# A change to a kernel

A Trainium2 kernel in raw Bass. Each change is traced through the code before it is run; then its result is given, and at the end why.

## The inputs

From the reference program:

~~~python
kernel_name = 'mk_conv_attn_hybrid_d2_conv_nchw128_r2_8d187c'
~~~

The reference program's inputs, by name, type and shape:

~~~text
x: float32 [4, 64, 32, 32]
L0_conv_gamma: float32 [64]
L0_conv_beta: float32 [64]
L0_conv_W_in: float32 [256, 64]
L0_conv_conv_w: float32 [128, 1, 4]
L0_conv_conv_b: float32 [128]
L0_conv_W_x: float32 [36, 128]
L0_conv_W_dt: float32 [128, 4]
L0_conv_b_dt: float32 [128]
L0_conv_A_log: float32 [128, 16]
L0_conv_D_skip: float32 [128]
L0_conv_W_out: float32 [64, 128]
L0_conv_W_p: float32 [64, 64]
L0_conv_b_p: float32 [64]
L0_conv_s1: float32 [1]
L0_conv_s2: float32 [1]
L1_attn_Wq: float32 [64, 64]
L1_attn_Wk: float32 [64, 64]
L1_attn_Wv: float32 [64, 64]
L1_ffn_ffn_w1: float32 [33, 19, 64, 256]
L1_ffn_ffn_b1: float32 [33, 19, 256]
L1_ffn_ffn_w2: float32 [33, 19, 256, 64]
L1_ffn_ffn_b2: float32 [33, 19, 64]
L1_ffn_wq: float32 [33, 19, 64, 64]
L1_ffn_wk: float32 [33, 19, 64, 64]
L1_ffn_wv: float32 [33, 19, 64, 64]
L1_ffn_wo: float32 [33, 19, 64, 64]
L1_ffn_attn_mask: bool [33, 19]
L1_ffn_ffn_mask: bool [33, 19]
~~~

## The kernel

This version passes the check below. Parts that the changes do not touch are left out, as marked.

~~~python
import concourse.bass as bass
from concourse import mybir
from contextlib import ExitStack
FP32 = mybir.dt.float32
BF16 = mybir.dt.bfloat16
I32 = mybir.dt.int32
U32 = mybir.dt.uint32
U8 = mybir.dt.uint8
ALU = mybir.AluOpType
ACT = mybir.ActivationFunctionType
AX = mybir.AxisListType
B, C, L = 4, 64, 1024
DI, NS, DR = 128, 16, 4
NSEQ = 2 * B
NSTEP, NOPS, HID = 33, 19, 256
XW = L + 4
HALF = 512
T2C = 2 * L
VW = 66
EPS = 1e-5
SCALE = float(C) ** -0.5
IDN, PAIR, CEN, MEAN, CAUS, SELV, IOTA, PERM = 0, 128, 256, 384, 512, 640, 672, 744
CONSTW = PERM + C
MASKW = -(-NSTEP * NOPS // 4)
def atleast(eng, sem, value):
    if not isinstance(value, int) or value > 0:
        eng.wait_ge(sem, value)
# ... lines 28 to 30 left out
def build_scan(nc, w, inp, scr):
    ctx = ExitStack()
    with ctx:
        def sb(name, shape, dt=FP32):
            return ctx.enter_context(nc.sbuf_tensor(name, shape, dt))
        def ps(name, shape):
            return ctx.enter_context(nc.psum_tensor(name, shape, FP32))
        def sem(name):
            return ctx.enter_context(nc.semaphore(name))
        POOLED = (1, 3, 6, 8, 10, 12, 14)
        NP = len(POOLED)
        NHH, NHC, NCC, NDA, NDB, LAG = 4, 3, 4, 3, 2, 3
        LAST, UNITS, SKIP_AT = NSEQ - 1, NS * NSEQ, 8
        u2 = [sb(f"u2_{i}", [DI, L]) for i in range(2)]
        gate = sb("gate", [DI, L])
        dt = [sb(f"dt_{i}", [DI, L]) for i in range(2)]
        dtu = [sb(f"dtu_{i}", [DI, L]) for i in range(2)]
        yg = [sb(f"yg_{i}", [DI, L]) for i in range(2)]
# ... lines 49 to 56 stand in the diff
        dbu = [sb(f"dbu_{i}", [DI, L]) for i in range(NDB if NP else 0)]
        th = sb("th", [DI, L])
        ex, rl = sb("ex", [DI, L]), sb("rl", [DI, L])
        pb = [ps(f"pb_{i}", [DI, L]) for i in range(2)]
        px = [ps(f"px_{h}", [128, HALF]) for h in range(2)]
        py = ps("py", [DI, L])
# ... lines 63 to 65 left out
        px_full = [sem(f"px_full{h}") for h in range(2)]
        px_free = [sem(f"px_free{h}") for h in range(2)]
        x_act, u_done, hi_done, mid_done, lo_done, bcf_done = (
# ... lines 69 to 75 left out
        ident, xs = w["cst"][:, IDN:IDN + 128], w["xs"]
        def half(h):
            return slice(h * HALF, (h + 1) * HALF)
        def pooled(u):
            return u % NS in POOLED
        def pool_count(u):
            return NP * (u // NS) + sum(1 for n in POOLED if n < u % NS)
        def own_count(u):
            return u - pool_count(u)
# ... lines 85 to 103 stand in the diff
            return freed_gate(min(2 * b + 2, LAST)) + 1
# ... lines 105 to 125 stand in the diff
        x_in = [sem(f"x_in{p}") for p in range(2)]
        scaled, turned, turn_out, s_spread, vec_used = sem("scaled"), sem("turned"), sem("turn_out"), sem("s_spread"), sem("vec_used")
        a_exp, stats_done, aggr_done, pair_done, gn_chain = (
# ... lines 129 to 136 stand in the diff
            return ((s % 2) * B + s // 2) * XW
        block = ctx.enter_context(nc.Block())
# ... lines 139 to 168 stand in the diff
            nc.tensor.matmul(px[h][:, :], w["wdt"][:, :], u2[s % 2][:, half(h)], start=True, stop=False,
                             skip_group_check=True).then_inc(px_full[h], 1)
        def pe_dt_add(pe, s, h):
            pe.wait_ge(ln_done, 2 * s + h + 1)
            nc.tensor.matmul(px[h][:, :], ident, ex[:, half(h)], start=False, stop=False, skip_group_check=True)
            nc.tensor.matmul(px[h][:, :], ident, rl[:, half(h)], start=False, stop=True,
                             skip_group_check=True).then_inc(px_full[h], 1)
# ... lines 176 to 182 stand in the diff
            q, n = divmod(u, NS)
            if n == 0:
                pe.wait_ge(lo_done, 2 * q + 2)
            atleast(pe, scan_done, u - 1)
            for h in range(2):
                last = nc.tensor.matmul(pb[u % 2][:, half(h)], w["sel"][:, n, :], bc3[q % 2][:, half(h)], start=True, stop=True)
# ... lines 189 to 200 left out
        def pe_out_early(pe, b, h):
            pe.wait_ge(px_free[h], freed_out(b))
            for s in range(2):
                at = (s * B + b) * XW + 3 + h * HALF
                nc.tensor.matmul(px[h][:, :], w["skip"][:, s, :], xs[0:C, at:at + HALF], start=(s == 0), stop=False)
        def pe_out_late(pe, b, h):
            pe.wait_ge(y_free, 2 * (2 * b + 1) + h + 1)
# ... lines 208 to 240 stand in the diff
        def pe_dev(pe, p, h):
            pe.wait_ge(z0_done, 2 * p + h + 1)
            nc.tensor.matmul(dev_at[p][h], cst[:, CEN:CEN + 128], z0[p][:, half(h)], start=True, stop=True).then_inc(dev_done, 1)
        def pe_var(pe, p, h):
            pe.wait_ge(sq_done, 2 * p + h + 1)
# ... lines 246 to 268 stand in the diff
        def pe_wp(pe):
            pe.wait_ge(wpg_done, 1)
            pe.wait_ge(late_out, len(late))
            nc.tensor.matmul(late_at(0), cst[:, CEN:CEN + 128], wpg, start=True, stop=True)
            nc.tensor.matmul(pb[0][:, 128:129], wpT, w["bet"][:, :], start=True, stop=True).then_inc(wp_full, 1)
        @block.tensor
# ... lines 275 to 318 stand in the diff
            for u in range(UNITS):
                q, n = divmod(u, NS)
# ... lines 321 to 351 left out
        def act_x(act, s, h):
            act.wait_ge(px_full[h], full(s, X))
# ... lines 354 to 372 stand in the diff
            nc.scalar.activation(rl[:, half(h)], px[h][:, :], ACT.Relu, bias=w["bdt"][:, :]).then_inc(d_read, 1)
        def act_one(act, s, h):
            act.wait_ge(d_read, 2 * s + h + 1)
            nc.scalar.activation(ex[:, half(h)], ex[:, half(h)], ACT.Exp, scale=-1.0).then_inc(e_done, 1)
            act.wait_ge(e_done, 2 * s + h + 1)
            nc.scalar.activation(px[h][:, :], ex[:, half(h)], ACT.Identity, bias=w["mone"][:, :], scale=-1.0).then_inc(one_done, 1)
        def act_ln(act, s, h):
            act.wait_ge(lost_done, 2 * s + h + 1)
            nc.scalar.activation(px[h][:, :], px[h][:, :], ACT.Ln, scale=-1.0).then_inc(ln_done, 1)
        def act_dt_out(act, s, h):
            act.wait_ge(px_full[h], full(s, ADD))
            atleast(act, scan_done, NS * (s - 1))
            nc.scalar.activation(dt[s % 2][:, half(h)], px[h][:, :], ACT.Copy).then_inc(dt_done, 1)
        def act_gate(act, q, h):
            act.wait_ge(px_full[h], full_gate(q))
            nc.scalar.activation(th[:, half(h)], px[h][:, :], ACT.Tanh, scale=0.5).then_inc(g_act, 1)
        def act_exp(act, u):
            if u >= UNITS:
                return
            q, n = divmod(u, NS)
            if n == 0:
                act.wait_ge(dt_done, 2 * q + 2)
            if pooled(u):
                atleast(act, scan_done, u - 1)
                to = pb[u % 2]
            else:
                k = own_count(u)
# ... lines 400 to 402 left out
                to = da[k % NDA]
# ... lines 404 to 411 left out
        def _(act):
            act.dma_start(cst[:, :], inp["consts"]).then_inc(cst_in, 16)
            for row in (0, 64, 96, 32):
                act.dma_start(nat[row:row + 32, NBC, :], inp["W_x"][DR:DR + 32, :]).then_inc(act_w_in, 16)
            act.dma_start(nat_x, inp["W_x"][0:DR, :]).then_inc(act_w_in, 16)
            act.dma_start(nat_dt, inp["W_dt"]).then_inc(act_w_in, 16)
            act.preload_act_table_set("natural_log_exp_and_others")
# ... lines 419 to 429 stand in the diff
            def inverse(p, h):
                act.wait_ge(var_done, 2 * p + h + 1)
# ... lines 432 to 452 stand in the diff
            act_exp(act, 0)
            for u in range(UNITS):
                q, n = divmod(u, NS)
# ... lines 456 to 479 left out
        def dve_u(dve, s, h):
            dve.wait_ge(x_act, 2 * s + h + 1)
            if s >= 2:
                dve.wait_ge(hc_used, 2 * (NS * (s - 2) + SKIP_AT) + 2)
            nc.vector.scalar_tensor_tensor(u2[s % 2][:, half(h)], th[:, half(h)], 1.0, px[h][:, :],
                                           ALU.add, ALU.mult).then_inc(u_done, 1)
            dve.wait_ge(u_done, 2 * s + h + 1)
            dve.sem_inc(px_free[h], 1)
        def dve_lost(dve, s, h):
            dve.wait_ge(one_done, 2 * s + h + 1)
            nc.vector.scalar_tensor_tensor(ex[:, half(h)], px[h][:, :], 1.0, ex[:, half(h)],
                                           ALU.add, ALU.add).then_inc(lost_done, 1)
        def dve_dtu(dve, s, h):
            dve.wait_ge(dt_done, 2 * s + h + 1)
            if s >= 2:
                dve.wait_ge(pooled_done, NP * (s - 1))
            nc.vector.tensor_tensor(dtu[s % 2][:, half(h)], px[h][:, :], u2[s % 2][:, half(h)], ALU.mult).then_inc(dtu_done, 1)
            dve.wait_ge(dtu_done, 2 * s + h + 1)
            dve.sem_inc(px_free[h], 1)
        def dve_gate(dve, q, h):
            dve.wait_ge(g_act, 2 * q + h + 1)
            nc.vector.scalar_tensor_tensor(gate[:, half(h)], th[:, half(h)], 1.0, px[h][:, :],
                                           ALU.add, ALU.mult).then_inc(px_free[h], 1)
        def dve_unit(dve, u):
# ... lines 504 to 517 left out
            nc.vector.tensor_tensor_scan(hh[u % NHH][:, :], decay[:, :], drive[:, :], 0.0,
                                         ALU.mult, ALU.add).then_inc(scan_done, 1)
        def dve_y(dve, q):
            for h in range(2):
                dve.wait_ge(hc_used, 2 * NS * (q + 1) - 1 + h)
                if q >= 2:
# ... lines 524 to 530 stand in the diff
            dve.wait_ge(x_in[p], 16)
            for h in range(2):
                nc.vector.bn_stats(stats[:, p, h, :], w["xst"][:, p * L + h * HALF:p * L + (h + 1) * HALF]).then_inc(stats_done, 1)
# ... lines 534 to 542 left out
        def dve_normed(dve, p, h):
            dve.wait_ge(grs_done, p + 1)
            dve.wait_ge(gn_chain, 3 * p + 3)
            at = p * L + h * HALF
            nc.vector.tensor_scalar(z0[p][:, half(h)], w["xst"][:, at:at + HALF], gm[:, p:p + 1], grs[:, p:p + 1],
# ... lines 548 to 561 stand in the diff
            if n == 0:
                dve.wait_ge(late_out, 1)
                nc.vector.tensor_scalar(wpg, wpT, w["gam"][:, :], None, ALU.mult).then_inc(wpg_done, 1)
        @block.vector
        def _(dve):
            dve.wait_ge(win_in, 16 * 2)
            for slot, lo, hi in ((NCA, 3, 2), (NCB, 1, 0)):
                for part, tap in ((0, lo), (1, hi)):
                    nc.vector.tensor_scalar(nat[:, slot, C * part:C * part + C], win[:, 0, :],
# ... lines 571 to 614 stand in the diff
                    dve_y(dve, q - 1)
# ... lines 616 to 626 left out
            dve_y(dve, LAST)
        def pool_hc(pool, u):
            pool.wait_ge(scan_done, u + 1)
            pool.wait_ge(c_in[u % NCC], 16 * (u // NCC + 1))
            atleast(pool, hc_used, 2 * (u - NHC + 1))
            nc.gpsimd.tensor_tensor(hc[u % NHC][:, :], hh[u % NHH][:, :], cc[u % NCC][:, :], ALU.mult).then_inc(hc_done, 1)
        def pool_drive(pool, u):
            if u >= UNITS or not pooled(u):
                return
            k, q = pool_count(u), u // NS
# ... lines 637 to 643 left out
        def _(pool):
# ... lines 645 to 650 left out
            for r in range(2):
                s = slice(C * r, C * r + C)
# ... lines 653 to 688 stand in the diff
                pool_drive(pool, u + 2)
# ... lines 690 to 704 left out
        def sp_b(sp, u):
# ... lines 706 to 710 left out
            atleast(sp, pooled_done, k - 1)
            sp.dma_start(bb[k % 2][:, :], scr[q % 2, n:n + 1, :].broadcast_to((128, L))).then_inc(bb_in[k % 2], 16)
# ... lines 713 to 733 stand in the diff
                    sp_scratch(sp, q + 1)
class Attention:
    GRP = T2C // 128
    def __init__(self, nc, ctx, w, causal):
        tag = "l1_" if causal else "ex_"
        def sb(name, shape):
            return ctx.enter_context(nc.sbuf_tensor(tag + name, shape, FP32))
        def ps(name, shape):
            return ctx.enter_context(nc.psum_tensor(tag + name, shape, FP32))
        def sem(name):
            return ctx.enter_context(nc.semaphore(tag + name))
# ... lines 745 to 757 left out
        self.turned, self.pts_dve, self.pts_act = sem("turned"), sem("pts_dve"), sem("pts_act")
# ... lines 759 to 761 left out
        for sem, count in counts:
            eng.sem_inc(sem, count)
    def prime_pe(self, pe):
        for sem, count in ((self.q_full, 4), (self.k_full, 4), (self.v_full, 4), (self.s_full, 2 * self.GRP),
                           (self.turned, 4 * self.GRP), (self.o_full, self.GRP)):
            pe.sem_inc(sem, count)
    def prime_act(self, act):
        for sem, count in ((self.q_out, 4), (self.v_act, 2), (self.p_done, 2 * self.GRP), (self.pts_act, 2 * self.GRP), (self.rb_out, self.GRP)):
            act.sem_inc(sem, count)
    def prime_dve(self, dve):
        for sem, count in ((self.k_out, 4), (self.v_dve, 2), (self.nm_done, 2 * self.GRP), (self.pts_dve, 2 * self.GRP),
                           (self.rc_done, self.GRP), (self.o_out, self.GRP)):
# ... lines 774 to 847 left out
                nc.tensor.matmul(self.s[r][:, plain:n], self.w["cst"][:, IDN:IDN + 128], self.w["cst"][:, CAUS:CAUS + 128],
                                 start=False, stop=True, skip_group_check=True).then_inc(self.s_full, 1)
    def pe_turn(self, pe, k, g, r):
        nc = self.nc
        pe.wait_ge(self.p_done, 2 * (self.GRP * k + g) + r + 1)
        if g == 0 and r == 0:
            pe.wait_ge(self.q_out, 4 * k + 4)
            pe.wait_ge(self.k_out, 4 * k + 4)
        for h, (a, m) in enumerate(self.halves(g)):
            if r == 0:
                before = self.halves_before(g - 1) + len(self.halves(g - 1)) if g else 0
                atleast(pe, self.pts_act, 2 * self.GRP * k + before)
            else:
                pe.wait_ge(self.pts_dve, self.evacs_done(k, g) + len(self.halves(g)))
            for j in range(a, a + m, 128):
                last = nc.tensor.transpose(self.pt[:, j:j + 128], self.p[g % 2][r][:, j:j + 128],
                                           self.w["cst"][:, IDN:IDN + 128])
            last.then_inc(self.turned, 1)
# ... lines 866 to 908 left out
    def dve_turned(self, dve, k, g):
        for h, (a, m) in enumerate(self.halves(g)):
            dve.wait_ge(self.turned, self.turns_done(k, g, 0) + h + 1)
            atleast(dve, self.o_full, self.GRP * k + g - 1)
            self.nc.vector.tensor_copy(self.pts[g % 2][0][:, a:a + m], self.pt[:, a:a + m]).then_inc(self.pts_dve, 1)
# ... lines 914 to 972 left out
        def sb(name, shape):
            return ctx.enter_context(nc.sbuf_tensor(name, shape, FP32))
        def sem(name):
            return ctx.enter_context(nc.semaphore(name))
        at = Attention(nc, ctx, w, causal=True)
        za, t1, zq = sb("za", [128, T2C]), sb("t1", [128, T2C]), sb("zq", [128, T2C])
        sq, sd = sb("lsq", [128, T2C]), sb("lsd", [128, T2C])
        xst, mask_in, code_chain = w["xst"], sem("mask_in"), sem("code_chain")
# ... lines 981 to 984 left out
        wp_full, t1_done, t2_done = sem("wp_full"), sem("t1_done"), sem("t2_done")
# ... lines 986 to 989 left out
        dev_at = [at.s[0][:, 0:HALF], at.s[0][:, HALF:L], at.ob[:, :], at.rb[:, :]]
        var_at = [at.s[1][:, 0:HALF], at.s[1][:, HALF:L], at.pt[:, 0:HALF], at.pt[:, HALF:L]]
        def pe_norm(pe, call, src, ready, after=None):
            for c in range(NCH):
                ready(pe, c)
                nc.tensor.matmul(dev_at[c], w["cst"][:, CEN:CEN + 128], src[:, col(c)],
                                 start=True, stop=True).then_inc(ln_dev, 1)
            for c in range(NCH):
                pe.wait_ge(ln_sq, NCH * call + c + 1)
                nc.tensor.matmul(var_at[c], w["cst"][:, MEAN:MEAN + 128], sq[:, col(c)],
                                 start=True, stop=True).then_inc(ln_var, 1)
# ... lines 1001 to 1044 left out
                    nc.tensor.matmul(dev_at[c], w["wp"][:, :], w["xm2"][:, col(c)], start=True, stop=True).then_inc(wp_full, 1)
# ... lines 1046 to 1063 left out
                nc.vector.scalar_tensor_tensor(t1[:, col(c)], za[:, col(c)], w["bp"][:, :], xst[:, col(c)],
                                               ALU.add, ALU.add).then_inc(t1_done, 1)
# ... lines 1066 to 1073 left out
def build_experts(nc, w, inp, out):
    ctx = ExitStack()
    with ctx:
        def sb(name, shape, dt=FP32):
            return ctx.enter_context(nc.sbuf_tensor(name, shape, dt))
        def sem(name):
            return ctx.enter_context(nc.semaphore(name))
        at = Attention(nc, ctx, w, causal=False)
# ... lines 1082 to 1100 left out
        def run(eng, attend, feed, select=None, end=None):
# ... lines 1102 to 1211 left out
                nc.tensor.transpose(at.ob[:, 0:128], h[:, 0:128], w["cst"][:, IDN:IDN + 128]).then_inc(row_full, 1)
# ... lines 1213 to 1234 left out
        def _(dve):
# ... lines 1236 to 1299 left out
def program(nc, inp, out):
    ctx = ExitStack()
    with ctx:
# ... lines 1303 to 1310 stand in the diff
            for name, shape in scan_only.items():
                w[name] = scans.enter_context(nc.sbuf_tensor("w_" + name, shape, FP32))
            w["sel"] = scans.enter_context(nc.sbuf_tensor("w_sel", [128, NS, 128], BF16))
# ... lines 1314 to 1320 stand in the diff
        w["code"] = ctx.enter_context(nc.sbuf_tensor("w_code", [1, 2 * NSTEP * NOPS + NOPS], FP32))
# ... lines 1322 to 1335 left out
    for part in (0, 64, 96):
# ... lines 1337 to 1339 left out
def kernel(**inputs):
# ... lines 1341 to 1351 left out
    for name, a in arrays.items():
        inp[name[3:]] = nc.dram_tensor(name, a.shape, mybir.dt.from_np(a.dtype), kind="ExternalInput").ap()
# ... lines 1354 to 1357 left out
~~~

## The check

Each version is built for the chip and then run in the instruction-level simulator with its race detector on. The run must end, and the outputs must be finite and agree with the reference within bounds. A version can fail by a data race, a semaphore race, a deadlock, NaN or inf, wrong values, a read of memory that it has not written, or a refusal by the build. The simulator fills memory that was never written with NaN and refuses most reads of bytes that still belong to an earlier tile.

## Change 1, to the kernel above

~~~diff
--- before.py
+++ after.py
@@ -49,8 +49,7 @@
         bc3 = [sb(f"bc3_{i}", [128, L], BF16) for i in range(2)]
         bcf = sb("bcf", [32, L])
         da = [sb(f"da_{i}", [DI, L]) for i in range(NDA)]
-        hh_all = sb("hh", [DI, NHH * L])
-        hh = [hh_all[:, i * L:(i + 1) * L] for i in range(NHH)]
+        hh = [sb(f"hh_{i}", [DI, L]) for i in range(NHH)]
         hc = [sb(f"hc_{i}", [DI, L]) for i in range(NHC)]
         cc = [sb(f"cc_{i}", [DI, L]) for i in range(NCC)]
         bb = [sb(f"bb_{i}", [DI, L]) for i in range(2 if NP else 0)]
@@ -85,19 +84,23 @@
         def outs_before(q):
             return max(0, (q - 1) // 2)
         X, BC, BHI, BMID, DT, ADD = range(1, 7)
-        FIRST = {X: 1, DT: 2, BC: 3, BHI: 4, BMID: 5, ADD: 6}
         def full(s, piece):
-            if s == 0 and piece in FIRST:
-                return FIRST[piece]
-            return 7 * s - (1 if s else 0) + (outs_before(s - 1) if s else 0) + piece
+            if s == 0:
+                return {X: 1, DT: 2, ADD: 3}[piece]
+            return 7 * s - 4 + outs_before(s - 1) + piece
         def bc_at(s, h):
             return px[h][:, :] if s else pb[1][:, h * HALF:(h + 1) * HALF]
+        def wait_bc(eng, s, h, piece):
+            if s:
+                eng.wait_ge(px_full[h], full(s, piece))
+            else:
+                eng.wait_ge(bc0_full[h], piece - X)
         def full_gate(q):
             return full(q + 1, 7) if q < LAST else full(q + 1, 1)
         def full_out(b):
             return full_gate(min(2 * b + 2, LAST)) + 1
         def freed(s, piece):
-            return 4 * s - (1 if s else 0) + (outs_before(s - 1) if s else 0) + piece
+            return 4 * s - (2 if s else 0) + (outs_before(s - 1) if s else 0) + piece
         def freed_gate(q):
             return freed(q + 1, 3) if q < LAST else freed(q + 1, 0)
         def freed_out(b):
@@ -105,21 +108,23 @@
         cst = w["cst"]
         nat = gate[:, :].rearrange("p (s c) -> p s c", c=128)
         NCA, NCB, NBC, NO, NP_, NQ, NK, NV = range(8)
+        nat2 = da[1][:, 0:512].rearrange("p (s c) -> p s c", c=128)
         win = yg[0][:, 0:2 * C].rearrange("p (j c) -> p j c", j=2)
         nat_x, nat_dt, conv_w, a_log = yg[0][0:DR, 128:256], yg[0][:, 256:260], yg[0][:, 260:264], yg[0][:, 264:280]
         vecs, svec = yg[0][0:6, 384:512], yg[0][0:2, 512:640]
         wdtT = yg[0][0:DR, 640:768]
         wpg, wpT = yg[0][:, 768:896], yg[0][:, 896:1024]
         sval = sb("sval", [2, 1])
-        a_in = sem("a_in")
+        mixed_done = sem("mixed_done")
+        a_in, bc0_full = sem("a_in"), [sem(f"bc0_full{h}") for h in range(2)]
         stats, mv = sb("stats", [128, 2, 2, 6]), sb("mv", [128, 2, 2])
         gm, gdev, grs = sb("gm", [128, 2]), sb("gdev", [128, 2]), sb("grs", [128, 2])
-        z0 = [dbu[p] for p in range(2)]
-        zn = [hh_all[:, 2 * p * L:2 * p * L + 1 + L] for p in range(2)]
+        z0, zn = [dbu[p] for p in range(2)], [hh[p] for p in range(2)]
         sq, sd = [dt[1], u2[1]], [dtu[1], yg[1]]
-        dev_at = [[pb[p][:, h * HALF:(h + 1) * HALF] for h in range(2)] for p in range(2)]
+        aff = [[hc[0], hc[1]], [hc[2], hh[3]]]
+        dev_at = [[t[:, h * HALF:(h + 1) * HALF] for h in range(2)] for t in (pb[0], py)]
         var_at = [[px[h][:, :] for h in range(2)], [pb[0][:, h * HALF:(h + 1) * HALF] for h in range(2)]]
-        pg = [pb[p][:, 0:2] for p in range(2)]
+        pg = [dev_at[p][0][:, 0:2] for p in range(2)]
         ones_set, pad_set, nat_set = sem("ones_set"), sem("pad_set"), sem("nat_set")
         cst_in, win_in, vec_in, act_w_in, late_in, s_in = (
             sem("cst_in"), sem("win_in"), sem("vec_in"), sem("act_w_in"), sem("late_in"), sem("s_in"))
@@ -129,8 +134,9 @@
             sem("a_exp"), sem("stats_done"), sem("aggr_done"), sem("pair_done"), sem("gn_chain"))
         gsd_done, grs_done, z0_done, dev_done, sq_done, var_done = (
             sem("gsd_done"), sem("grs_done"), sem("z0_done"), sem("dev_done"), sem("sq_done"), sem("var_done"))
-        sd_done, rs_done, zn_done, perm_done, xs_done, edge_done = (
-            sem("sd_done"), sem("rs_done"), sem("zn_done"), sem("perm_done"), sem("xs_done"), sem("edge_done"))
+        sd_done, rs_done, zn_done, lo_set, hi_set, aff_done = (
+            sem("sd_done"), sem("rs_done"), sem("zn_done"), sem("lo_set"), sem("hi_set"), sem("aff_done"))
+        xs_in = [sem(f"xs_in{s}") for s in range(NSEQ)]
         late_turned, late_out, wpg_done, wp_full = sem("late_turned"), sem("late_out"), sem("wpg_done"), sem("wp_full")
         sel_done, small_done = sem("sel_done"), sem("small_done")
         def xs_at(s):
@@ -139,30 +145,29 @@
         def pe_x(pe, s, h):
             atleast(pe, px_free[h], freed(s, 0))
             if s == 0:
-                pe.wait_ge(xs_done, h + 1)
-                pe.wait_ge(edge_done, 1)
-                pe.wait_ge(sd_done, h + 1)
-                pe.wait_ge(turn_out, 2)
+                pe.wait_ge(lo_set, h + 1)
+                pe.wait_ge(hi_set, h + 1)
+                pe.wait_ge(rs_done, h + 1)
+            elif h == 0:
+                pe.wait_ge(xs_in[s], 32)
             at = xs_at(s) + h * HALF
-            nc.tensor.matmul(px[h][:, :], w["wca"][:, :], xs[:, at + 3:at + 3 + HALF], start=True, stop=False)
-            nc.tensor.matmul(px[h][:, :], w["wcb"][:, :], xs[:, at + 1:at + 1 + HALF], start=False, stop=True).then_inc(px_full[h], 1)
+            nc.tensor.matmul(px[h][:, :], w["wca"][:, s % 2, :], xs[:, at + 3:at + 3 + HALF], start=True, stop=False)
+            nc.tensor.matmul(px[h][:, :], w["wcb"][:, s % 2, :], xs[:, at + 1:at + 1 + HALF], start=False, stop=True).then_inc(px_full[h], 1)
         def pe_bc(pe, s, h):
             pe.wait_ge(u_done, 2 * s + h + 1)
             if s:
                 pe.wait_ge(px_free[h], freed(s, 1))
-            else:
-                pe.wait_ge(zn_done, 4)
             nc.tensor.matmul(bc_at(s, h), w["wbc"][:, :], u2[s % 2][:, half(h)], start=True, stop=False,
-                             skip_group_check=True).then_inc(px_full[h], 1)
+                             skip_group_check=True).then_inc(px_full[h] if s else bc0_full[h], 1)
         def pe_bc_less_hi(pe, s, h):
             pe.wait_ge(hi_done, 2 * s + h + 1)
             pe.wait_ge(bcf_done, 2 * s + h + 1)
             nc.tensor.matmul(bc_at(s, h), w["less"][:, 0, :], bc3[s % 2][:, half(h)], start=False, stop=False,
-                             skip_group_check=True).then_inc(px_full[h], 1)
+                             skip_group_check=True).then_inc(px_full[h] if s else bc0_full[h], 1)
         def pe_bc_less_mid(pe, s, h):
             pe.wait_ge(mid_done, 2 * s + h + 1)
             nc.tensor.matmul(bc_at(s, h), w["less"][:, 1, :], bc3[s % 2][:, half(h)], start=False, stop=True,
-                             skip_group_check=True).then_inc(px_full[h], 1)
+                             skip_group_check=True).then_inc(px_full[h] if s else bc0_full[h], 1)
         def pe_dt(pe, s, h):
             pe.wait_ge(u_done, 2 * s + h + 1)
             pe.wait_ge(px_free[h], freed(s, 2) if s else 1)
@@ -176,7 +181,7 @@
         def pe_gate(pe, q, h):
             pe.wait_ge(px_free[h], freed_gate(q))
             at = xs_at(q) + h * HALF
-            nc.tensor.matmul(px[h][:, :], w["wg"][:, :], xs[0:C, at + 3:at + 3 + HALF], start=True, stop=True).then_inc(px_full[h], 1)
+            nc.tensor.matmul(px[h][:, :], w["wg"][:, q % 2, :], xs[0:C, at + 3:at + 3 + HALF], start=True, stop=True).then_inc(px_full[h], 1)
         def pe_b(pe, u):
             if u >= UNITS or pooled(u):
                 return
@@ -208,33 +213,37 @@
             for s in range(2):
                 last = nc.tensor.matmul(px[h][:, :], w["wo"][:, :], yg[s][:, half(h)], start=False, stop=(s == 1))
             last.then_inc(px_full[h], 1)
-        early = [(nat[:, NCA, :], 128, w["wca"][:, :], 1.0), (nat[:, NCB, :], 128, w["wcb"][:, :], 1.0),
-                 (vecs, 6, w["vcol"][:, :], 1.0), (nat[:, NBC, :], 128, w["wbc"][:, :], 0.5),
-                 (nat_dt, 128, wdtT, 1.0)]
-        later = [(win[:, 1, :], 128, w["wg"][:, :], 1.0), (nat[:, NO, :], 128, w["wo"][:, :], 0.25),
+        early = [(nat[:, NCA, :], 128, w["wca"][:, 0, :], 1.0), (nat[:, NCB, :], 128, w["wcb"][:, 0, :], 1.0),
+                 (vecs[:, :], 6, w["vcol"][:, 0, :], 1.0), (nat_dt, 128, wdtT, 1.0), (nat[:, NBC, :], 128, w["wbc"][:, :], 0.5)]
+        later = [(win[:, 1, :], 128, w["wg"][:, 0, :], 1.0), (nat[:, NO, :], 128, w["wo"][:, :], 0.25),
                  (svec, 2, w["scol"][:, :], 1.0)]
+        mixed = [(nat2[:, 0, :], 128, w["wca"][:, 1, :], 1.0), (nat2[:, 1, :], 128, w["wcb"][:, 1, :], 1.0),
+                 (nat2[:, 2, 0:C], 128, w["wg"][:, 1, :], 1.0), (nat2[0:6, 3, :], 6, w["vcol"][:, 1, :], 1.0)]
         late = [(nat[:, NP_, :], wpT), (nat[:, NQ, :], w["wq1"][:, :]), (nat[:, NK, :], w["wk1"][:, :]), (nat[:, NV, :], w["wv1"][:, :])]
-        turns = early + later
-        WDT = len(turns)
+        WDT = len(early)
+        turns = early + [None] + mixed + later
         def turn_at(n, shape=(128, 128)):
-            return py[0:shape[0], (n % 2) * HALF:(n % 2) * HALF + shape[1]]
+            return pb[1][0:shape[0], (n % 2) * HALF:(n % 2) * HALF + shape[1]]
         def late_at(n):
             return pb[0][:, (n % 2) * HALF:(n % 2) * HALF + 128]
         def pe_turn(pe, n):
-            src, rows, to, _ = turns[n]
             if n == 0:
                 pe.wait_ge(scaled, 4)
             if n == 2:
                 pe.wait_ge(vec_in, 16 * 6)
             if n == 3:
                 pe.wait_ge(act_w_in, 16 * 8)
-            if n == 7:
+            if n == WDT + 1:
+                pe.wait_ge(mixed_done, 6)
+            atleast(pe, turn_out, n - 1)
+            if n == WDT:
+                pe.wait_ge(turn_out, 4)
+                nc.tensor.matmul(turn_at(n), nat_x, wdtT, start=True, stop=True).then_inc(turned, 1)
+                return
+            src, rows, to, _ = turns[n]
+            if n == len(turns) - 1:
                 pe.wait_ge(s_spread, 2)
-            atleast(pe, turn_out, n - 1)
             nc.tensor.transpose(turn_at(n, to.shape), src, cst[0:rows, IDN:IDN + rows]).then_inc(turned, 1)
-        def pe_wdt(pe):
-            pe.wait_ge(turn_out, WDT)
-            nc.tensor.matmul(turn_at(WDT), nat_x, wdtT, start=True, stop=True).then_inc(turned, 1)
         def pe_pair(pe, p):
             pe.wait_ge(aggr_done, p + 1)
             nc.tensor.matmul(pg[p], cst[:, PAIR:PAIR + 128], mv[:, p, :], start=True, stop=True).then_inc(pair_done, 1)
@@ -246,23 +255,10 @@
             if p == 1:
                 pe.wait_ge(zn_done, h + 1)
             nc.tensor.matmul(var_at[p][h], cst[:, MEAN:MEAN + 128], sq[p][:, half(h)], start=True, stop=True).then_inc(var_done, 1)
-        def pe_perm(pe, k):
-            s, h = k // 2, k % 2
-            b, kind = s // 2, s % 2
-            p, rows = b // 2, slice(C * (b % 2), C * (b % 2) + C)
-            pe.wait_ge(zn_done, 2 * p + h + 1)
-            if k == 0:
-                pe.wait_ge(pad_set, 3)
-                pe.wait_ge(turn_out, WDT + 1)
-            atleast(pe, xs_done, k - 1)
-            order = cst[rows, PERM:PERM + C] if kind else cst[rows, IDN + rows.start:IDN + rows.stop]
-            for shift in range(2):
-                last = nc.tensor.matmul(py[C * shift:C * shift + C, half(k % 2)], order,
-                                        zn[p][rows, 1 - shift + h * HALF:1 - shift + (h + 1) * HALF], start=True, stop=True)
-            last.then_inc(perm_done, 1)
         def pe_late(pe):
             pe.wait_ge(late_in, 16 * 8)
             pe.wait_ge(sd_done, 4)
+            pe.wait_ge(turn_out, len(turns))
             for n, (src, to) in enumerate(late):
                 atleast(pe, late_out, n - 1)
                 nc.tensor.transpose(late_at(n), src, cst[:, IDN:IDN + 128]).then_inc(late_turned, 1)
@@ -275,44 +271,35 @@
         def _(pe):
             pe.wait_ge(cst_in, 16)
             pe_pair(pe, 0)
-            for n in range(len(early)):
+            for n in range(WDT + 1):
                 pe_turn(pe, n)
             for h in range(2):
                 pe_dev(pe, 0, h)
-            for n in range(len(early), WDT):
+            for h in range(2):
+                pe_var(pe, 0, h)
+            for n in range(WDT + 1, WDT + 5):
                 pe_turn(pe, n)
             for h in range(2):
-                pe_var(pe, 0, h)
+                pe_x(pe, 0, h)
+            for n in range(WDT + 5, len(turns)):
+                pe_turn(pe, n)
             pe_pair(pe, 1)
-            pe_wdt(pe)
+            for h in range(2):
+                pe_dt(pe, 0, h)
             for h in range(2):
                 pe_dev(pe, 1, h)
             for h in range(2):
-                pe_perm(pe, h)
+                pe_bc(pe, 0, h)
+            for h in range(2):
+                pe_bc_less_hi(pe, 0, h)
             for h in range(2):
                 pe_var(pe, 1, h)
             for h in range(2):
-                pe_x(pe, 0, h)
-            for h in range(2):
-                pe_perm(pe, 2 + h)
-            for h in range(2):
-                pe_dt(pe, 0, h)
-                pe_bc(pe, 0, h)
-                pe_perm(pe, 4 + h)
+                pe_dt_add(pe, 0, h)
+            for h in range(2):
+                pe_bc_less_mid(pe, 0, h)
             pe_late(pe)
-            for h in range(2):
-                pe_bc_less_hi(pe, 0, h)
-                pe_perm(pe, 6 + 2 * h)
-                pe_perm(pe, 7 + 2 * h)
-            for h in range(2):
-                pe_bc_less_mid(pe, 0, h)
-                pe_perm(pe, 10 + 2 * h)
-                pe_perm(pe, 11 + 2 * h)
             pe_wp(pe)
-            for h in range(2):
-                pe_dt_add(pe, 0, h)
-                pe_perm(pe, 14 + h)
-            pe.wait_ge(edge_done, NSEQ)
             pe.wait_ge(small_done, 2)
             pe.wait_ge(sel_done, 5)
             pe_b(pe, 0)
@@ -354,19 +341,20 @@
             nc.scalar.activation(th[:, half(h)], px[h][:, :], ACT.Tanh, bias=w["hcb"][:, :], scale=0.5)
             nc.scalar.activation(px[h][:, :], px[h][:, :], ACT.Identity, bias=w["cb"][:, :]).then_inc(x_act, 1)
         def act_hi(act, s, h):
-            act.wait_ge(px_full[h], full(s, BC))
+            wait_bc(act, s, h, BC)
             atleast(act, b_full, own_count(NS * (s - 1)))
             nc.scalar.activation(bc3[s % 2][:, half(h)], bc_at(s, h), ACT.Copy).then_inc(hi_done, 1)
             atleast(act, scr_in, 16 * s)
             nc.scalar.activation(bcf[:, half(h)], bc_at(s, h)[0:32, :], ACT.Copy).then_inc(bcf_done, 1)
         def act_mid(act, s, h):
-            act.wait_ge(px_full[h], full(s, BHI))
+            wait_bc(act, s, h, BHI)
             nc.scalar.activation(bc3[s % 2][64:128, half(h)], bc_at(s, h)[64:128, :], ACT.Copy).then_inc(mid_done, 1)
         def act_lo(act, s, h):
-            act.wait_ge(px_full[h], full(s, BMID))
+            wait_bc(act, s, h, BMID)
             nc.scalar.activation(bc3[s % 2][96:128, half(h)], bc_at(s, h)[96:128, :], ACT.Copy).then_inc(lo_done, 1)
-            act.wait_ge(lo_done, 2 * s + h + 1)
-            act.sem_inc(px_free[h], 1)
+            if s:
+                act.wait_ge(lo_done, 2 * s + h + 1)
+                act.sem_inc(px_free[h], 1)
         def act_dt(act, s, h):
             act.wait_ge(px_full[h], full(s, DT))
             nc.scalar.activation(ex[:, half(h)], px[h][:, :], ACT.Abs, bias=w["bdt"][:, :])
@@ -419,11 +407,6 @@
             for r in range(2):
                 act.dma_start(nat[C * r:C * r + C, NO, :], inp["W_out"]).then_inc(act_w_in, 16)
             act.wait_ge(ones_set, 2)
-            def group(p):
-                act.wait_ge(gn_chain, 3 * p + 3)
-                nc.scalar.activation(gdev[:, p:p + 1], gdev[:, p:p + 1], ACT.Ln, bias=w["eps"][:, :]).then_inc(gsd_done, 1)
-                act.wait_ge(gsd_done, p + 1)
-                nc.scalar.activation(grs[:, p:p + 1], gdev[:, p:p + 1], ACT.Exp, scale=-0.5).then_inc(grs_done, 1)
             def square(p, h):
                 act.wait_ge(dev_done, 2 * p + h + 1)
                 nc.scalar.activation(sq[p][:, half(h)], dev_at[p][h], ACT.Square).then_inc(sq_done, 1)
@@ -432,21 +415,45 @@
                 nc.scalar.activation(sd[p][:, half(h)], var_at[p][h], ACT.Ln, bias=w["eps"][:, :]).then_inc(sd_done, 1)
                 act.wait_ge(sd_done, 2 * p + h + 1)
                 nc.scalar.activation(sd[p][:, half(h)], sd[p][:, half(h)], ACT.Exp, scale=-0.5).then_inc(rs_done, 1)
+            def group(p):
+                act.wait_ge(gn_chain, 3 * p + 3)
+                nc.scalar.activation(gdev[:, p:p + 1], gdev[:, p:p + 1], ACT.Ln, bias=w["eps"][:, :]).then_inc(gsd_done, 1)
+                act.wait_ge(gsd_done, p + 1)
+                nc.scalar.activation(grs[:, p:p + 1], gdev[:, p:p + 1], ACT.Exp, scale=-0.5).then_inc(grs_done, 1)
+            def raised(h):
+                act.wait_ge(zn_done, h + 1)
+                if h == 0:
+                    act.wait_ge(turn_out, 3)
+                    act.wait_ge(pad_set, 1)
+                nc.scalar.activation(xs[C:128, 4 + h * HALF:4 + (h + 1) * HALF], zn[0][0:C, half(h)], ACT.Identity,
+                                     bias=w["bet"][0:C, :], scale=w["gam"][0:C, :]).then_inc(hi_set, 1)
             group(0)
             for h in range(2):
                 square(0, h)
-            inverse(0, 0)
-            inverse(0, 1)
+            for h in range(2):
+                inverse(0, h)
+            for h in range(2):
+                raised(h)
+            act.preload_act_table_set("exp_and_others")
+            act.wait_ge(small_done, 1)
+            for h in range(2):
+                act_x(act, 0, h)
+            act.preload_act_table_set("natural_log_exp_and_others")
             group(1)
-            for h in range(2):
-                square(1, h)
-            for h in range(2):
-                inverse(1, h)
             act.wait_ge(a_in, 16)
             nc.scalar.activation(w["aneg"][:, :], a_log, ACT.Exp).then_inc(a_exp, 1)
-            act.preload_act_table_set("exp_and_others")
-            act.wait_ge(small_done, 1)
-            for piece in (act_x, act_dt, act_hi, act_one, act_mid, act_lo, act_ln, act_dt_out):
+            for piece in (act_dt, act_one):
+                for h in range(2):
+                    piece(act, 0, h)
+            for h in range(2):
+                square(1, h)
+            for h in range(2):
+                act_hi(act, 0, h)
+            for h in range(2):
+                act_ln(act, 0, h)
+            for h in range(2):
+                inverse(1, h)
+            for piece in (act_mid, act_dt_out, act_lo):
                 for h in range(2):
                     piece(act, 0, h)
             act.wait_ge(small_done, 2)
@@ -524,7 +531,7 @@
                     dve.wait_ge(px_full[h], full_out(q // 2 - 1))
                 nc.vector.tensor_tensor(yg[q % 2][:, half(h)], py[:, half(h)], gate[:, half(h)], ALU.mult).then_inc(y_free, 1)
         def dve_turned(dve, n):
-            to, by = turns[n][2:] if n < WDT else (w["wdt"][:, :], 0.5)
+            to, by = (w["wdt"][:, :], 0.5) if n == WDT else turns[n][2:]
             dve.wait_ge(turned, n + 1)
             nc.vector.tensor_scalar(to, turn_at(n, to.shape), by, None, ALU.mult).then_inc(turn_out, 1)
         def dve_stats(dve, p):
@@ -548,14 +555,14 @@
                                     ALU.subtract, ALU.mult).then_inc(z0_done, 1)
         def dve_zn(dve, p, h):
             dve.wait_ge(rs_done, 2 * p + h + 1)
-            nc.vector.tensor_tensor(zn[p][:, 1 + h * HALF:1 + (h + 1) * HALF], dev_at[p][h], sd[p][:, half(h)], ALU.mult).then_inc(zn_done, 1)
-        def dve_xs(dve, k):
-            s, h = k // 2, k % 2
-            dve.wait_ge(perm_done, k + 1)
-            if k == 0:
+            nc.vector.tensor_tensor(zn[p][:, half(h)], dev_at[p][h], sd[p][:, half(h)], ALU.mult).then_inc(zn_done, 1)
+        def dve_lowered(dve, h):
+            dve.wait_ge(zn_done, h + 1)
+            if h == 0:
                 dve.wait_ge(turn_out, 3)
-            at = xs_at(s) + 3 + h * HALF
-            nc.vector.tensor_scalar(xs[:, at:at + HALF], py[:, half(h)], w["gam"][:, :], w["bet"][:, :], ALU.mult, ALU.add).then_inc(xs_done, 1)
+                dve.wait_ge(pad_set, 1)
+            nc.vector.tensor_scalar(xs[0:C, 3 + h * HALF:3 + (h + 1) * HALF], zn[0][0:C, half(h)], w["gam"][0:C, :], w["bet"][0:C, :],
+                                    ALU.mult, ALU.add).then_inc(lo_set, 1)
         def dve_late(dve, n):
             dve.wait_ge(late_turned, n + 1)
             nc.vector.tensor_copy(late[n][1], late_at(n)).then_inc(late_out, 1)
@@ -571,44 +578,37 @@
                                             conv_w[:, tap:tap + 1], None, ALU.mult).then_inc(scaled, 1)
             dve_stats(dve, 0)
             dve_group(dve, 0)
-            for n in range(len(early)):
+            for n in range(WDT + 1):
                 dve_turned(dve, n)
             for h in range(2):
                 dve_normed(dve, 0, h)
+            nc.vector.tensor_scalar(w["hcb"][:, :], w["cb"][:, :], 0.5, None, ALU.mult).then_inc(small_done, 1)
             dve_stats(dve, 1)
-            for n in range(len(early), WDT):
+            for h in range(2):
+                dve_zn(dve, 0, h)
+                dve_lowered(dve, h)
+            for n in range(WDT + 1, WDT + 5):
+                dve_turned(dve, n)
+            for n in range(WDT + 5, len(turns)):
                 dve_turned(dve, n)
             dve_group(dve, 1)
-            dve_turned(dve, WDT)
-            for h in range(2):
-                dve_zn(dve, 0, h)
+            for h in range(2):
+                dve_u(dve, 0, h)
             for h in range(2):
                 dve_normed(dve, 1, h)
-            for h in range(2):
-                dve_xs(dve, h)
-            nc.vector.tensor_scalar(w["hcb"][:, :], w["cb"][:, :], 0.5, None, ALU.mult).then_inc(small_done, 1)
             dve.wait_ge(a_exp, 1)
             nc.vector.tensor_scalar(w["aneg"][:, :], w["aneg"][:, :], -1.0, None, ALU.mult).then_inc(small_done, 1)
             for h in range(2):
+                dve_lost(dve, 0, h)
+            for h in range(2):
                 dve_zn(dve, 1, h)
             for h in range(2):
-                dve_xs(dve, 2 + h)
-            for h in range(2):
-                dve_u(dve, 0, h)
-                dve_xs(dve, 4 + h)
+                dve_dtu(dve, 0, h)
             for n in range(len(late)):
                 dve_late(dve, n)
-            for k in range(6, 14):
-                dve_xs(dve, k)
             dve.wait_ge(wp_full, 1)
             nc.vector.tensor_copy(w["wp"][:, :], late_at(0))
-            nc.vector.tensor_tensor(w["bp"][:, :], w["vcol"][:, 5:6], pb[0][:, 128:129], ALU.add)
-            for h in range(2):
-                dve_lost(dve, 0, h)
-            for h in range(2):
-                dve_xs(dve, 14 + h)
-            for h in range(2):
-                dve_dtu(dve, 0, h)
+            nc.vector.tensor_tensor(w["bp"][:, :], w["vcol"][:, 0, 5:6], pb[0][:, 128:129], ALU.add)
             for u in range(UNITS):
                 q, n = divmod(u, NS)
                 if n == LAG and q > 0:
@@ -653,36 +653,42 @@
                 for slot, name in ((NP_, "W_p"), (NQ, "Wq"), (NK, "Wk"), (NV, "Wv")):
                     pool.dma_start(nat[s, slot, s], inp[name]).then_inc(late_in, 16)
             nc.gpsimd.memset(svec, 1.0).then_inc(s_spread, 1)
-            for p in range(2):
-                nc.gpsimd.memset(zn[p][:, 0:1], 0.0).then_inc(pad_set, 1)
-            nc.gpsimd.memset(xs[:, :].rearrange("p (s t) -> p s t", t=XW)[:, :, 0:3], 0.0).then_inc(pad_set, 1)
+            nc.gpsimd.memset(xs[:, :].rearrange("p (s t) -> p s t", t=XW)[:, :, 0:4], 0.0).then_inc(pad_set, 1)
+            def shuffled(cols):
+                return cols.rearrange("p (x y) -> p y x", y=8)
+            pool.wait_ge(win_in, 16 * 2)
+            for slot, lo, hi in ((0, 3, 2), (1, 1, 0)):
+                for part, tap in ((0, lo), (1, hi)):
+                    nc.gpsimd.tensor_scalar(nat2[:, slot, C * part:C * part + C].rearrange("p (y x) -> p y x", y=8), shuffled(win[:, 0, :]),
+                                            conv_w[:, tap:tap + 1], None, ALU.mult).then_inc(mixed_done, 1)
+            nc.gpsimd.tensor_copy(nat2[:, 2, 0:C].rearrange("p (y x) -> p y x", y=8), shuffled(win[:, 1, :])).then_inc(mixed_done, 1)
+            pool.wait_ge(vec_in, 16 * 6)
+            nc.gpsimd.tensor_copy(nat2[0:6, 3, :].rearrange("p (r y x) -> p r y x", r=2, y=8),
+                                  vecs.rearrange("p (r x y) -> p r y x", r=2, y=8)).then_inc(mixed_done, 1)
             pool.wait_ge(s_in, 32)
             pool.wait_ge(s_spread, 1)
             nc.gpsimd.tensor_scalar(svec, svec, sval[:, :], None, ALU.mult).then_inc(s_spread, 1)
             pool.wait_ge(cst_in, 16)
             nc.gpsimd.tensor_scalar(w["less"][:, 0, :], cst[:, IDN:IDN + 128], -1.0, None, ALU.mult).then_inc(sel_done, 1)
-            def pool_edge(s):
-                pool.wait_ge(xs_done, 2 * s + 1)
-                nc.gpsimd.memset(xs[C:128, xs_at(s) + 3:xs_at(s) + 4], 0.0).then_inc(edge_done, 1)
             nc.gpsimd.tensor_scalar(w["less"][:, 1, 0:96], cst[:, IDN:IDN + 96], 0.0, None, ALU.mult).then_inc(sel_done, 1)
             nc.gpsimd.tensor_scalar(w["less"][:, 1, 96:128], cst[:, IDN + 96:IDN + 128], -1.0, None, ALU.mult).then_inc(sel_done, 1)
-            pool.wait_ge(sel_done, 3)
-            pool_edge(0)
-            pool.wait_ge(edge_done, 1)
             nc.gpsimd.tensor_copy(w["sel"][:, :, :], cst[:, SELV:SELV + NS].unsqueeze(2).broadcast_to((128, NS, 128))).then_inc(sel_done, 1)
-            pool.wait_ge(sel_done, 4)
-            pool_edge(1)
-            pool.wait_ge(edge_done, 2)
-            pool.wait_ge(turn_out, WDT)
-            for i in range(2):
+            def affine(p, kind):
+                if kind and p == 0:
+                    pool.wait_ge(turn_out, WDT + 5)
+                pool.wait_ge(zn_done, 2 * p + 2)
+                nc.gpsimd.tensor_scalar(aff[p][kind][:, :], zn[p][:, :], w["vcol"][:, kind, 3:4], w["vcol"][:, kind, 4:5],
+                                        ALU.mult, ALU.add).then_inc(aff_done, 1)
+            affine(0, 1)
+            affine(0, 0)
+            pool.wait_ge(turn_out, len(turns))
+            for i, at in ((0, IDN), (1, PERM)):
                 for r in range(2):
-                    nc.gpsimd.tensor_scalar(w["skip"][:, i, C * r:C * r + C], cst[0:C, IDN:IDN + C],
+                    nc.gpsimd.tensor_scalar(w["skip"][:, i, C * r:C * r + C], cst[0:C, at:at + C],
                                             w["scol"][0:C, i:i + 1], None, ALU.mult)
             nc.gpsimd.tensor_scalar(w["dskd"][:, :], cst[:, IDN:IDN + 128], w["dsk"][:, :], None, ALU.mult).then_inc(sel_done, 1)
-            pool.wait_ge(sel_done, 5)
-            for s in range(2, NSEQ):
-                pool_edge(s)
-            pool.wait_ge(edge_done, NSEQ)
+            affine(1, 0)
+            affine(1, 1)
             for u in range(2):
                 pool_drive(pool, u)
             for u in range(UNITS):
@@ -713,21 +719,33 @@
         @block.sync
         def _(sp):
             xd = inp["x"].rearrange("(p r) c h w -> p (r c) (h w)", r=2)
-            sp.dma_start(w["xst"][:, 0:L], xd[0, :, :]).then_inc(x_in[0], 16)
+            for p in range(2):
+                sp.dma_start(w["xst"][:, p * L:(p + 1) * L], xd[p, :, :]).then_inc(x_in[p], 16)
             sp.dma_start(win, inp["W_in"].rearrange("(j d) c -> d j c", j=2)).then_inc(win_in, 16)
             sp.dma_start(conv_w, inp["conv_w"].rearrange("d a k -> d (a k)")).then_inc(win_in, 16)
-            sp.dma_start(w["xst"][:, L:T2C], xd[1, :, :]).then_inc(x_in[1], 16)
             for i, name in ((0, "conv_b"), (1, "b_dt"), (2, "D_skip")):
                 sp.dma_start(vecs[i:i + 1, :], inp[name].rearrange("(a d) -> a d", a=1)).then_inc(vec_in, 16)
             for i, name in ((3, "gamma"), (4, "beta"), (5, "b_p")):
                 sp.dma_start(vecs[i:i + 1, :].rearrange("a (r c) -> a r c", r=2),
                              inp[name].rearrange("(a r c) -> a r c", a=1, r=1).broadcast_to((1, 2, C))).then_inc(vec_in, 16)
             sp.dma_start(a_log, inp["A_log"]).then_inc(a_in, 16)
+            def spread(s):
+                b, kind = s // 2, s % 2
+                p, rows = b // 2, slice(C * (b % 2), C * (b % 2) + C)
+                sp.wait_ge(aff_done, 2 * p + (1 if kind != p else 2))
+                sp.wait_ge(pad_set, 1)
+                sp.dma_start(xs[0:C, xs_at(s) + 3:xs_at(s) + 3 + L], aff[p][kind][rows, :]).then_inc(xs_in[s], 16)
+                sp.dma_start(xs[C:128, xs_at(s) + 4:xs_at(s) + 4 + L], aff[p][kind][rows, :]).then_inc(xs_in[s], 16)
+            for s in (1, 3, 2):
+                spread(s)
             sp_scratch(sp, 0)
             for u in range(3):
                 sp_b(sp, u)
             for u in range(UNITS):
                 q, n = divmod(u, NS)
+                if u == 4:
+                    for s in range(4, NSEQ):
+                        spread(s)
                 sp_c(sp, u)
                 sp_b(sp, u + 3)
                 if n == 8 and q < LAST:
@@ -1303,8 +1321,8 @@
         shapes = {"cst": [128, CONSTW], "bp": [128, 1],
                   "eps": [128, 1], "mone": [128, 1], "wp": [128, 128], "wq1": [128, 128], "wk1": [128, 128], "wv1": [128, 128],
                   "xm2": [128, T2C], "xst": [128, T2C]}
-        scan_only = {"xs": [128, NSEQ * XW], "vcol": [128, 6], "hcb": [128, 1],
-                     "scol": [128, 2], "aneg": [128, NS], "wca": [128, 128], "wcb": [128, 128], "wg": [C, 128],
+        scan_only = {"xs": [128, NSEQ * XW], "vcol": [128, 2, 6], "hcb": [128, 1],
+                     "scol": [128, 2], "aneg": [128, NS], "wca": [128, 2, 128], "wcb": [128, 2, 128], "wg": [C, 2, 128],
                      "wbc": [128, 128], "wdt": [128, 128], "wo": [128, 128], "dskd": [128, 128], "skip": [C, 2, 128]}
         w = {name: ctx.enter_context(nc.sbuf_tensor("w_" + name, shape, FP32)) for name, shape in shapes.items()}
         with ExitStack() as scans:
@@ -1314,7 +1332,7 @@
             w["less"] = scans.enter_context(nc.sbuf_tensor("w_less", [128, 2, 128], BF16))
             scr = nc.dram_tensor("scr", (2, 32, L), FP32, kind="Internal").ap()
             for i, name in enumerate(("cb", "bdt", "dsk", "gam", "bet")):
-                w[name] = w["vcol"][:, i:i + 1]
+                w[name] = w["vcol"][:, 0, i:i + 1]
             build_scan(nc, w, inp, scr)
         w["t2"] = ctx.enter_context(nc.sbuf_tensor("w_t2", [128, T2C], FP32))
         w["h"] = ctx.enter_context(nc.sbuf_tensor("w_h", [128, T2C], FP32))
~~~

### Trace

1. Hunks in order.
- `hh_all` is split into four tensors `hh_0..3`.
- `full`, `freed`, `wait_bc`: step 0's B/C pieces move from `px_full` to the new `bc0_full`.
- New aliases: `nat2`=`da[1]`, `zn`=`hh[0..1]`, `aff`=[[hc0,hc1],[hc2,hh3]]; `dev_at[1]` moves to `py`.
- Semaphores `xs_in`, `lo_set`, `hi_set`, `aff_done`, `mixed_done` are new.
- `pe_x`: new waits; `pe_x` and `pe_gate`: weights indexed by `s % 2` and `q % 2`; `pe_bc*`: step 0 raises `bc0_full`, and `pe_bc` loses its `zn_done` wait.
- Turn list: `mixed` added, the `wdt` product becomes entry WDT, transposes go to `pb[1]`.
- `pe_perm`, `dve_xs` and `pool_edge` are removed; PE, ACT and DVE prologues are reordered.
- ACT gets `raised`, DVE `dve_lowered`, Pool the shuffles and `affine`, SP `spread` DMAs.
- Shapes of `vcol`, `wca`, `wcb`, `wg` grow.

2. Counts. For s=0, `px_full[h]` gets X, DT, ADD: 1, 2, 3. `full(1, X)` = 7-4+0+1 = 4, the next increment. `px_free` gets 2 in step 0 (`dve_u`, `dve_dtu`); `act_lo` now skips it. `freed(1,0)` = 4-2 = 2. `bc0_full` gets 1, 2, 3, and `piece - X` for BC, BHI, BMID is 1, 2, 3. The counts agree.

3. Turns. WDT = 5; indices 0-4 early, 5 the product, 6-9 mixed, 10-12 later; total 13. Entry 5 waits `turn_out` 4, which covers `wdtT` at index 3. `mixed_done` receives 4+1+1 = 6, as waited. `affine(0, 1)` waits `turn_out` 10, which covers the mixed `vcol` at index 9. `raised` and `dve_lowered` wait 3, covering `vcol[:,0]` at index 2. The last `scol` turn waits `s_spread` 2.

4. Can the prologue deadlock? PE: turns 0-5, dev0, var0, turns 6-9, x, turns 10-12, pair1, dt, dev1, bc, hi, var1, add, mid. DVE: turned 0-5, normed0, `hcb`, stats1, zn0/lowered, turned 6-12, group1, u, normed1. ACT: group0, square0, inverse0, raised, x, group1, dt, one. `group(1)` on ACT needs DVE group1, which needs `pair_done` after turn 12; none of these needs `group(1)`. `dve_u` needs `x_act`, issued before `group(1)`. DVE then `dve_lost(0)` needs `one_done`, which needs `pe_dt`; `pe_dt` needs only `u_done` and `px_free` 1. ACT `square(1)` needs dev1, after `dve_normed(1)`. `pe_dt_add` needs `act_ln`, issued before `inverse(1)`, whose `var_done` does not need the add. No cycle in the printed lines.

5. PSUM. `px` holds var0; `pe_x` waits `rs_done` h+1, which follows the Ln read. `pb[0]` holds pair0, dev0, then var1; var1 waits `zn_done` h+1, so dev0's half is read first; `pe_late` waits `sd_done` 4. `pb[1]` holds transposes, then B/C; `pe_bc` waits `u_done`, and DVE issues `dve_u` after every `dve_turned` in its strict FIFO. The hi correction waits for `hi_done` and `bcf_done` of the same half, and halves are separate 2 KiB banks. Closed.

6. Convolution layout. Pads are columns 0..3; the low half writes 3..1026 and the high half 4..1027, with XW = 1028. For s=0 both writers wait `pad_set` 1; for others, `spread` waits it. The taps read up to at+3+1023 = 1026 within written bytes. Operand legality: `affine`, the shuffles and the `skip` scaling touch SBUF only, so GpSimd meets no PSUM.

7. `aff_done` values. Pool runs affine (0,1), (0,0), (1,0), (1,1), giving 1 to 4. `spread(s)` waits `2 * p + (1 if kind != p else 2)`: s=1 waits 1, s=2 waits 2, s=4 waits 3, s=5 waits 4. The reads come after their writes.

8. Overwrites of `zn`: scan u=0 writes `hh[0]`, which Pool reads in `affine(0, *)`. Unit 0 takes B through `pe_b(pe, 0)`, behind `sel_done` 5, whose last increment Pool issues after those affines. Closed.

9. When may the `aff` buffers be overwritten? `aff[1][0]` is `hc[2]`; `pool_hc(2)` writes `hc[u % NHC]` = `hc[2]`. `aff[1][1]` is `hh[3]`; scan u=3 writes `hh[u % NHH]` = `hh[3]`. Their DMA readers, spreads 4..7, are issued by `if u == 4:`, after `sp_c` for u=0..3 and `sp_b` through 6. Is a reader's completion awaited before these writes?

10. The readers signal only `xs_in[s]`. That name is new, so no unchanged, left-out line can wait on it; its only printed wait is `pe.wait_ge(xs_in[s], 32)` in `pe_x`. For s=4 that wait belongs to the feed of sequence 4, around units 48 and later, not unit 2 or 3. `pool_hc(2)` waits `scan_done` 3, `c_in[2]` at 16 and `hc_used` for u=2 (2*(2-3+1) = 0, skipped). `c_in[2]` comes from `sp_c(2)`, issued before spreads 4..7, so even in-order DMA completion would give no edge.

11. Does the other direction order them? On SP the printed gate before u=4 is `sp_b(6)`, k=2, waiting `pooled_done` 1, plus `aff_done`. Spread 4 can therefore be reading `hc[2]` while Pool writes products there, and spreads 5 and 7 can read `hh[3]` while the scan writes it. No semaphore separates them.

12. Same question for `hc[0]` and `hc[1]`: spreads 1, 3, 2 precede `sp_scratch(0)` and `sp_c(0)` on SP, and `pool_hc(0)` waits `c_in[0]`. The Trainium skill's DMA page says completion is not FIFO per issuing engine, but also that within one queue of one SDMA engine, when a later descriptor completes, an earlier one has finished reading; `xs_in[2]` is awaited only by `pe_x(2)`. This is the weaker pair, which `c_in[0]` may already order.

13. Space: `wca`, `wcb` and `wg` grow by 512 bytes per partition each, `vcol` by 24; `hh` keeps its size. Small.

14. Weighing: the counts, turn order and prologue hold up. The late spreads lack any completion edge to the reuse of `hc[2]` and `hh[3]`, independent of queue-order assumptions; the early spreads are weaker. Wrong values in sequences 4..7 would be the consequence only if a write came before the spread had finished reading, whereas the missing order exists on every schedule. The forecast is a data race between a spread DMA read and a Pool or Vector write.

Verdict before the run: it fails with a data race (chance of passing: 22 in 100).

### Result

The version failed with a data race.

~~~text
RaceCondition: Single-core race (core 0)
READ(w_less) without proper synchronization with prior op WRITE(w_less) which is Pool instruction #28, but this READ is only synchronized with Pool instructions through #27.
Prior Instruction I-2946 :  PL TensorScalarPtr wait:S[cst_in]>=16 out=[dt.bfloat16@w_less_set:[[256, 128], [1, 128]]] in=[dt.float32@w_cst_set:[[808, 128], [1, 128]], -1] op0=AluOpType.mult reverse0=False op1=AluOpType.bypass reverse1=False apply_transpose=False is_tensor_scalar_addr=False is_scalar_tensor_tensor=False is_tensor_tensor_scan=False negate_second_output=False  update:S[sel_done]++1
Current Instruction I-121 :  PE Matmult wait:S[bcf_done]>=1 out=[dt.float32@pb_1_set:[[1024, 128], [1, 512]]] in=[dt.bfloat16@bc3_0_set:[[1024, 128], [1, 512]], dt.bfloat16@w_less_set:[[256, 128], [1, 128]]] start_tensor_calc=False stop_tensor_calc=False tile_size=(128, 128) tile_position=(0, 0)  update:S[bc0_full0]++1
~~~

## Trying a fix

PE I-121 is `pe_bc_less_hi(pe, 0, 0)`. It reads `w["less"][:, 0, :]`, written by Pool #28 with `sel_done` 1, but waits only for `hi_done` and `bcf_done`. Formerly `pe_x` waited `edge_done` 1, which Pool gave after `sel_done` 3; change 1 removed both. One wait for `sel_done` 3 at the first reader covers all three writes, and `pe_bc_less_mid`. Other edges are missing too. With `dve_lost` moved ahead of `w["bp"]` and the wait for `edge_done` gone, `pe_b(pe, 0)` can overwrite `pb[0]` before DVE has read it; a fifth `late_out` cures that. Steps 9 to 11 name the spreads still reading `hc[2]` and `hh[3]`; `xs_in` must reach 32 before those buffers are rewritten, and the diff makes the writes of `hc[0]` and `hc[1]` wait too.

~~~diff
--- before.py
+++ after.py
@@ -161,4 +161,6 @@
                              skip_group_check=True).then_inc(px_full[h] if s else bc0_full[h], 1)
         def pe_bc_less_hi(pe, s, h):
+            if s == 0:
+                pe.wait_ge(sel_done, 3)
             pe.wait_ge(hi_done, 2 * s + h + 1)
             pe.wait_ge(bcf_done, 2 * s + h + 1)
@@ -301,4 +303,5 @@
             pe_late(pe)
             pe_wp(pe)
+            pe.wait_ge(late_out, len(late) + 1)
             pe.wait_ge(small_done, 2)
             pe.wait_ge(sel_done, 5)
@@ -523,4 +526,7 @@
             dve.wait_ge(da_done, u + 1)
             atleast(dve, hc_done, u - NHH + 1)
+            if u == 3:
+                for s in (5, 7):
+                    dve.wait_ge(xs_in[s], 32)
             nc.vector.tensor_tensor_scan(hh[u % NHH][:, :], decay[:, :], drive[:, :], 0.0,
                                          ALU.mult, ALU.add).then_inc(scan_done, 1)
@@ -609,5 +615,5 @@
             dve.wait_ge(wp_full, 1)
             nc.vector.tensor_copy(w["wp"][:, :], late_at(0))
-            nc.vector.tensor_tensor(w["bp"][:, :], w["vcol"][:, 0, 5:6], pb[0][:, 128:129], ALU.add)
+            nc.vector.tensor_tensor(w["bp"][:, :], w["vcol"][:, 0, 5:6], pb[0][:, 128:129], ALU.add).then_inc(late_out, 1)
             for u in range(UNITS):
                 q, n = divmod(u, NS)
@@ -630,4 +636,6 @@
             pool.wait_ge(c_in[u % NCC], 16 * (u // NCC + 1))
             atleast(pool, hc_used, 2 * (u - NHC + 1))
+            for s in ((2,), (1, 3), (4, 6))[u] if u < 3 else ():
+                pool.wait_ge(xs_in[s], 32)
             nc.gpsimd.tensor_tensor(hc[u % NHC][:, :], hh[u % NHH][:, :], cc[u % NCC][:, :], ALU.mult).then_inc(hc_done, 1)
         def pool_drive(pool, u):
~~~

Pool reaches `sel_done` 3 without PE, so the new wait closes the `w_less` read and cannot close a cycle there. The fifth `late_out` follows `wp_full`, after every PE wait on the first four. SP reaches spreads 4 to 7 behind `pooled_done` 1, which Pool gives before its unit loop, so the `xs_in` waits should end. Left-out SP waits could still stall them, and another edge lost in the reordering may show. Chance of passing: 72 in 100.

The patched version failed with a data race.

~~~text
RaceCondition: Single-core race (core 0)
WRITE(pb_1) without proper synchronization with prior op READ(pb_1) which is Activation instruction #51, but this WRITE is only synchronized with Activation instructions through #50.
Prior Instruction I-1216 : ACT Activation wait:S[bc0_full0]>=3 out=[dt.bfloat16@bc3_0_set+98304:[[1024, 32], [1, 512]]] in=[dt.float32@pb_1_set+98304:[[1024, 32], [1, 512]], 0, 1, 0] func=ActivationFunctionType.Copy  update:S[lo_done]++1
Current Instruction I-1222 : ACT Activation out=[dt.float32@pb_1_set:[[1024, 128], [1, 1024]]] in=[dt.float32@dt_0_set:[[1024, 128], [1, 1024]], 0, dt.float32@w_aneg_set+1:[[16, 128], [1, 1]], 0] func=ActivationFunctionType.Exp  update:S[da_done]++1
~~~

### A second try, on top of the first

The first fault is gone: the `w_less` read is no longer reported, and another race that it hid shows. Activation #51, I-1216, is `act_lo(act, 0, 0)`: it reads `pb[1]` from partition 96 and raises `lo_done`. I-1222 is `act_exp(act, 1)`, whose pooled branch takes `pb[u % 2]`, so it writes all of `pb[1]`. Its `scan_done` wait has count 0 and is skipped, and ACT is synchronised only through #50. Change 1 put the wait for `lo_done` under `if s:` along with the `px_free` increment; only the increment had to go, because step 0's B/C now lies in `pb[1]`. A repair must let ACT see both reads complete, `lo_done` 1 and 2, before unit 1. Taking the wait out of the `if` supplies exactly that; `act_hi` and `act_mid` are already covered through `bc0_full`.

~~~diff
--- before.py
+++ after.py
@@ -356,6 +356,6 @@
             wait_bc(act, s, h, BMID)
             nc.scalar.activation(bc3[s % 2][96:128, half(h)], bc_at(s, h)[96:128, :], ACT.Copy).then_inc(lo_done, 1)
+            act.wait_ge(lo_done, 2 * s + h + 1)
             if s:
-                act.wait_ge(lo_done, 2 * s + h + 1)
                 act.sem_inc(px_free[h], 1)
         def act_dt(act, s, h):
~~~

For s = 0 the waits are for `lo_done` 1 and 2, each raised by the instruction just before, so no deadlock can come of them, and both reads of `pb[1]` precede the write by `act_exp(act, 1)`. No count changes: `px_free` still gets two increments in step 0. The remaining risk is in the unit loop, of which little is reached yet: left-out waits around the spreads, or another buffer reused across the prologue. That risk is moderate. Chance of passing: 76 in 100.

The patched version passed the check.

The run confirms that the five earlier edits and the moved `lo_done` wait together pass; the patched version was not run on a chip. It cures the faults reported. No run tested the `xs_in` waits or the fifth `late_out` alone. Given up: `less[:, 0, :]` needs only `sel_done` 1, and unit 3's scan and the first three `pool_hc` calls may wait for spreads. "Pool reaches `sel_done` 3 without PE" partly rests on left-out Pool lines, and so does the claim that Pool gives `pooled_done` 1 before its unit loop. The second try says that step 0's B/C "now lies in `pb[1]`"; `bc_at` is unchanged and put it there before the change too. The increment had to go because the new `freed` counts two `px_free` increments in step 0, where the old one counted three.

## Why change 1 failed

The first case turns on a rule that the message shows and the Trainium skill's big-picture page states: engines synchronize only through semaphores. PE's newest Pool edge at that point was `pe.wait_ge(s_spread, 2)` at the `svec` turn, placed in the code just before the first `less` write, and `pe.wait_ge(sel_done, 5)` stood only after `pe_wp`.

The second fault adds a rule of the check: program order on one engine is no edge where a later compute instruction overwrites bytes that an earlier compute instruction reads through another access pattern. Before the change ACT waited for `lo_done` of each half in step 0 as well, and that wait protected `pb[1]`.

A chip lacks the same edge to `less` and could multiply by unwritten weights; whether timing would expose it there is not run.

The trace in hindsight. The outcome was forecast rightly, by a cause that the first run did not report: steps 9 to 11 chose the `spread` reads of `aff`, while the message names `w_less`. Step 5 checked only the PSUM side of the hi correction, and step 3 noted "waits `s_spread` 2" without asking which later Pool writes it leaves uncovered.

Step 14 is false: "the counts, turn order and prologue hold up"; the prologue reads `less` with no edge. Step 2 saw that `act_lo` skips the `px_free` increment and missed that the `lo_done` wait went with it. Step 5 followed `pb[1]` to the B/C pieces and stopped before `act_exp` reuses it; it also stopped at `pe_late` for `pb[0]`, short of the `w["bp"]` read.

The `aff` fault of steps 9 to 11 likely exists in the failing version, but no run reported such a pair; the patched version orders those buffers through `xs_in`. Step 10's "around units 48" rested on left-out lines.

To carry over. When a change deletes, moves or makes conditional a wait or an increment that a wait counts (here on `edge_done`, and on `lo_done` in step 0), list every earlier access that wait also covered, such as the `less` writes or the reads of `pb[1]`, on the same engine too, and find a new edge for each access that now follows with none.
